# A change to a kernel

A Trainium2 kernel in raw Bass. Each change is traced through the code before it is run; then its result is given, and at the end why.

## The inputs

From the reference program:

~~~python
kernel_name = 'mk_decoder_preln_d1_seqx_r4_af1ab0'
~~~

The reference program's inputs, by name, type and shape:

~~~text
x: float32 [2, 512, 1024]
ctx_4096: float32 [2, 1024, 1024]
L0_attn_w_qkv: float32 [1536, 1024]
L0_attn_b_qkv: float32 [1536]
L0_attn_w_o: float32 [1024, 1024]
L0_attn_b_o: float32 [1024]
L0_xattn_x1_scale: float32 [1]
L0_xattn_x1_zp: float32 [1]
L0_xattn_x2_scale: float32 [1]
L0_xattn_x2_zp: float32 [1]
L0_ffn_W_org: float32 [1024, 1024]
L0_ffn_lora_down: float32 [8, 1024, 64]
L0_ffn_lora_up: float32 [8, 64, 1024]
L0_ffn_lora_keys: float32 [8, 128]
L0_ffn_Wq: float32 [128, 1024]
~~~

## The kernel

This version passes the check below. Parts that the changes do not touch are left out, as marked.

~~~python
from contextlib import ExitStack
import concourse.bass as bass
from concourse import mybir
F32 = mybir.dt.float32
F32R = mybir.dt.float32r
BF16 = mybir.dt.bfloat16
I32 = mybir.dt.int32
ALU = mybir.AluOpType
ACT = mybir.ActivationFunctionType
AX_X = mybir.AxisListType.X
P = 128
B, S, D = 2, 512, 1024
HD = 32
NH, NKV = 32, 8
GROUP = NH // NKV
NT = S // P
KD = D // P
CHUNKS = NKV // 2
QW = 2 * GROUP * HD
KW = 2 * HD
CW = QW + 2 * KW
NW = 512
NN = D // NW
# ... lines 24 to 26 left out
KCTX = 1024 // P
EPS = 1e-5
SCALE = HD ** -0.5
ROUTE_SCALE = 128 ** -0.5
MASKED = -1e20
RSQRT_SEED = float(0x5F3759DF)
ROUND = 12582912.0
HALF_RANGE = 128.0
# ... lines 35 to 40 stand in the diff
        self.value = {}
        self.owner = {}
        self.waited = {e: {} for e in self.queue}
    def issue(self, engine, call, after=(), signal=None, by=1):
        for token in after:
            if token is None:
                continue
            name, value = token
            if self.waited[engine].get(name, 0) < value:
                self.waited[engine][name] = value
                self.queue[engine].append(("wait", name, value))
        self.queue[engine].append(("do", call, signal, by))
        if signal is None:
            return None
        assert self.owner.setdefault(signal, engine) == engine
        self.value[signal] = self.value.get(signal, 0) + by
        return signal, self.value[signal]
    def replay(self, engine, handle, semaphores):
        for item in self.queue[engine]:
            if item[0] == "wait":
                handle.wait_ge(semaphores[item[1]], item[2])
            else:
                _, call, signal, by = item
                instruction = call(handle)
                if signal is not None:
                    instruction.then_inc(semaphores[signal], by)
def decoder_layer(nc, x, ctx_kv, w_qkv, b_qkv, w_o, b_o, w_org, lora_down, lora_up, keys, w_q,
                  quant, rope, ident, ident_b, mask_b, out):
    prog = Program()
    with ExitStack() as stack:
        def sb(name, shape, dt=F32):
            return stack.enter_context(nc.sbuf_tensor(name, shape, dt))
        def bank(name):
            return stack.enter_context(nc.psum_tensor(name, [P, 512], F32))
# ... lines 75 to 107 stand in the diff
        inv_scale = sb("inv_scale", [P, 4])
        shift = sb("shift", [P, 4])
        scale12 = sb("scale12", [P, 1])
        row_corr = sb("row_corr", [P, NT])
        stats = sb("stats", [P, 2, 6])
        mean_var = sb("mean_var", [P, 2])
# ... lines 114 to 125 left out
        pv_bank = bank("pv")
        dense_bank = [bank("dense0"), bank("dense1")]
        misc_bank = bank("misc")
        ready = {}
        issue = prog.issue
        def load(dst, src, name):
            ready[name] = issue("sync", lambda e: e.dma_start(dst, src), signal=f"dma_{name}", by=16)
        load(ident_sb[:, :], ident, "ident")
        def load_constants():
            load(rope_sb[:, :, :, :], rope.rearrange("(t p) a j -> p t a j", p=P), "rope")
            load(identb_sb[:, :], ident_b, "identb")
            load(mask_sb[:, :], mask_b, "mask")
# ... lines 138 to 145 stand in the diff
                                                      ALU.mult), signal="v_const")
            ready["quant_sb"] = issue("vector", lambda e: e.tensor_scalar(
                shift[:, :], quant_sb[:, :], -1.0, HALF_RANGE, ALU.mult, ALU.add), signal="v_const")
        pieces = []
        piece_ready = {}
        piece_used = {}
        stage_ready = {}
# ... lines 153 to 161 left out
        def fetch_piece():
            p = at["dma"]
            _, source, width = pieces[p]
# ... lines 165 to 171 left out
        def prepare_piece():
            p = at["prep"]
            kind, _, width = pieces[p]
            raw = stage[:, p % STAGE_SLOTS, 0:width]
            hi, lo = slot_hi(p, 0, width), slot_lo(p, 0, width)
            free = piece_used.get(p - W_SLOTS)
            if kind == "split":
                t = issue("scalar", lambda e: e.activation(hi, raw, ACT.Copy),
                          after=[stage_ready[p], free], signal="a_whi")
                eng = "gpsimd" if p % 3 == 1 else "vector"
# ... lines 182 to 189 stand in the diff
            while True:
                p, q = at["dma"], at["prep"]
                if p < len(pieces) and (p < STAGE_SLOTS or p - STAGE_SLOTS in stage_free):
                    fetch_piece()
                elif q < p and (q < W_SLOTS or q - W_SLOTS in piece_used):
                    prepare_piece()
                else:
                    break
        def quantise(eng, signal, raw, dst, which, after):
            t = issue(eng, lambda e: e.tensor_scalar(raw, raw, inv_scale[:, which:which + 1],
                                                     quant_sb[:, which + 1:which + 2], ALU.mult, ALU.add),
                      after=after, signal=signal)
            t = issue(eng, lambda e: e.tensor_scalar(raw, raw, 0.0, 255.0, ALU.max, ALU.min),
                      after=[t], signal=signal)
            return issue(eng, lambda e: e.tensor_scalar(dst, raw, ROUND, -(ROUND + HALF_RANGE),
                                                        ALU.add, ALU.add), after=[t], signal=signal)
        dense = []
# ... lines 207 to 217 stand in the diff
            t0 = step(lambda e: e.bn_stats(stats[:, 0, :], src[:, 0:512]), after)
            t1 = step(lambda e: e.bn_stats(stats[:, 1, :], src[:, 512:1024]), [t0])
            t = step(lambda e: e.bn_aggr(mean_var[:, :], stats[:, :, :]), [t1])
            t = step(lambda e: e.tensor_scalar(ve, mean_var[:, 1:2], EPS, None, ALU.add), [t])
            t = step(lambda e: e.tensor_scalar(vh, ve, -0.5, None, ALU.mult), [t])
            t = step(lambda e: e.tensor_scalar(ln_i[:, 0:1], ve.bitcast(I32), 1, None,
                                               ALU.logical_shift_right), [t])
            t = step(lambda e: e.tensor_scalar(ln_i[:, 1:2], ln_i[:, 0:1], -1.0, RSQRT_SEED,
                                               ALU.mult, ALU.add), [t])
            guess = ln_i[:, 1:2].bitcast(F32)
            for n in range(3):
# ... lines 229 to 244 stand in the diff
            done = issue("scalar", lambda e: e.activation(hi, src, ACT.Copy), after=[token], signal="a_xt")
            if parts == 2:
                done = issue("vector", lambda e: e.tensor_tensor(lo, src, hi.bitcast(F32), ALU.subtract),
                             after=[done], signal="v_xt")
            return misc_read(done)
        def gemm(count, kts, width, pids, moving_is_weight, act, needs, finish, passes=3, sum_first=False):
            tiles = ([-1] if sum_first else []) + list(range(count))
            for n in tiles:
                for k in range(kts):
                    def fn(n=n, k=k):
                        if k == 0:
                            dense_turn[0] ^= 1
                        turn = dense_turn[0]
# ... lines 258 to 279 left out
                        if n == tiles[-1]:
                            piece_used[p] = token
                            pump()
                        if k == kts - 1:
                            dense_free[turn] = finish(n, dst, token)
                    npass = 1 if n < 0 else passes
# ... lines 286 to 309 stand in the diff
            for dst, u, v in ((re_cos, re, cos), (im_sin, im, sin), (re_sin, re, sin), (im_cos, im, cos)):
                token = issue("gpsimd", lambda e, dst=dst, u=u, v=v: e.tensor_tensor(dst, u, v, ALU.mult),
                              after=[biased, ready["rope"], ready.get("rotated")], signal="g_rope")
            issue("gpsimd", lambda e: e.tensor_tensor(re, re_cos, im_sin, ALU.subtract),
                  after=[token], signal="g_rope")
            ready["rotated"] = issue("gpsimd", lambda e: e.tensor_tensor(im, re_sin, im_cos, ALU.add),
                                     signal="g_rope")
            return ready["rotated"]
        def project(n):
            b, c = divmod(n, CHUNKS)
            buf = n % 2
            pids = [add_piece("split", w_qkv[c, k * P:(k + 1) * P, :], CW) for k in range(KD)]
            last = 2 * (n - 2) + 1
# ... lines 323 to 334 stand in the diff
                ready[("qkv", n, t)] = t_last
                return done
            src_t = act_t[NORM_T[b]]
            gemm(NT, KD, CW, pids, True, lambda t, k, part: src_t[:, part, k, t * P:(t + 1) * P],
                 lambda t, k: [("norm1", b, t)] + (slot_read if k == KD - 1 else []), finish)
        def out_project(b):
            def start():
                prev = [ready[("xres_free", 1, t)] if b == 0 else ready[("stored", 0, t, NN - 1)] for t in range(NT)]
# ... lines 343 to 353 stand in the diff
            dense.append((0, need, start))
            src_t = act_t[ATTN_T[b]]
            for nb in range(NN):
                pids = [add_piece("split", w_o[k * P:(k + 1) * P, nb * NW:(nb + 1) * NW], NW)
                        for k in range(KD)]
                def finish(t, src, token, nb=nb):
                    dst = xres[:, t, nb * NW:(nb + 1) * NW]
# ... lines 361 to 395 stand in the diff
                            misc_bank[:, 0:2], dst[:, 0, k, t * P:(t + 1) * P], ones_r[:, 0:2],
                            start=(k == 0), stop=(k == KD - 1)),
                            after=[ready[("norm2", b, t)], ready["ones"]],
                            signal="t_small" if k == KD - 1 else None)
# ... lines 400 to 405 left out
                    misc_read(a)
                    ready[("row_corr", b, t)] = issue("vector", lambda e: e.tensor_tensor(
                        row_corr[:, t:t + 1], row_corr[:, t:t + 1], shift[:, 3:4], ALU.mult),
                        after=[a], signal="v_small")
# ... lines 410 to 423 stand in the diff
                pids = [add_piece("quantise", ctx_kv[b, k * P:(k + 1) * P, nb * NW:(nb + 1) * NW], NW)
                        for k in range(KCTX)]
# ... lines 426 to 452 stand in the diff
                pids = [add_piece("split", w_org[k * P:(k + 1) * P, nb * NW:(nb + 1) * NW], NW)
                        for k in range(KD)]
                def finish(t, src, token, nb=nb):
                    dst = xres[:, t, nb * NW:(nb + 1) * NW]
                    ready[("base", b, t, nb)] = issue(
                        "vector", lambda e: e.tensor_tensor(dst, src[:, :], dst, ALU.add),
                        after=[token, ready[("normed3", b, t)]], signal="v_res")
# ... lines 460 to 465 stand in the diff
                return issue("vector", call, after=after, signal="v_route")
            def mean():
                t = v(lambda e: e.tensor_reduce(mean_t[:, :], tok_sum[:, :, :].rearrange("p t k -> p k t"),
                                                AX_X, ALU.add), [ready[("tok_sum", b, NT - 1)]])
                t = v(lambda e: e.tensor_scalar(mean_t[:, :], mean_t[:, :], 1.0 / S, None, ALU.mult), [t])
# ... lines 471 to 491 left out
            def weigh():
# ... lines 493 to 498 left out
                t = misc_read(issue("scalar", lambda e: e.activation(
                    coef[:, 0, :], misc_bank[:, 0:E], ACT.Exp, bias=soft[:, 1:2], scale=ROUTE_SCALE,
                    accum_out=soft[:, 2:3]), after=[t], signal="a_route"))
# ... lines 502 to 509 left out
            def finish_down(m, src, token):
                hi, lo = lora_t[:, 0, m, :], lora_t[:, 1, m, :]
                c = coef_rows[:, m:m + 1]
                done = issue("scalar", lambda e: e.activation(hi, src[:, :], ACT.Copy, scale=c),
# ... lines 514 to 521 left out
            for nb in range(NN):
                pids = [add_piece("split", lora_up[k * P:(k + 1) * P, nb * NW:(nb + 1) * NW], NW)
                        for k in range(KR)]
                def finish(t, src, token, nb=nb):
                    dst = xres[:, t, nb * NW:(nb + 1) * NW]
                    done = issue("vector", lambda e: e.tensor_tensor(dst, src[:, :], dst, ALU.add),
# ... lines 528 to 532 left out
                gemm(NT, KR, NW, pids, True, lambda t, k, part: lora_t[:, part, k, t * P:(t + 1) * P],
                     lambda t, k: [("lora", b, k)], finish)
        attention = []
        score_free = [None, None]
        probt_free = [None, None]
# ... lines 538 to 544 stand in the diff
            def split(parts, slot, src, heads, layout):
                shape = [P, heads, 2, HD]
                wide = src.rearrange("p (h d) -> p h d", d=HD).unsqueeze(2).to_broadcast(shape)
                if layout == "hlhl":
                    v4 = parts[:, slot, 0:heads, :, :].rearrange("p h (two part) d -> p h two part d", part=2)
                    hi, lo = v4[:, :, :, 0, :], v4[:, :, :, 1, :]
# ... lines 551 to 558 stand in the diff
                if gl == 0:
                    t = split(k_parts, i % 2, qkv[:, buf, i, QW:QW + KW], 2, "hhll")
                    ready[("k_parts", n, i)] = t
                t = split(q_parts, i % 2, qkv[:, buf, i, gl * P:(gl + 1) * P], GROUP, "hlhl")
                ready[("q_parts", gi, i)] = t
            def turn():
                if gl == 0:
                    for h in range(2):
                        token = issue("tensor", lambda e, h=h: e.transpose(
                            misc_bank[:, h * P:(h + 1) * P],
                            k_parts[:, i % 2, h, :, :].rearrange("p a d -> p (a d)"), ident_sb[:, :]),
                            after=[ready[("k_parts", n, i)], misc_free[0], ready["ident"]],
                            signal="t_heads" if h == 1 else None)
                    heads_t_free[("k", i % 2)] = token
                    ready[("k_t", n, i)] = misc_read(issue("vector", lambda e: e.tensor_copy(
                        k_t[:, buf, :, i * P:(i + 1) * P],
                        misc_bank[:, 0:2 * P].rearrange("p (h c) -> p h c", h=2)),
                        after=[token], signal="v_kt"))
                for h in range(GROUP):
                    token = issue("tensor", lambda e, h=h: e.transpose(
                        misc_bank[:, h * P:(h + 1) * P],
                        q_parts[:, i % 2, h, :, :].rearrange("p a d -> p (a d)"), ident_sb[:, :]),
                        after=[ready[("q_parts", gi, i)], misc_free[0], ready["ident"]],
                        signal="t_heads" if h == GROUP - 1 else None)
                heads_t_free[("q", i % 2)] = token
                ready[("q_t", gi, i)] = misc_read(issue("scalar", lambda e: e.activation(
                    q_t[:, :, i * P:(i + 1) * P],
                    misc_bank[:, :].rearrange("p (h c) -> p h c", h=GROUP), ACT.Copy),
                    after=[token], signal="a_qt"))
            return (0, [("qkv", n, i)], prepare), (330, [("q_parts", gi, i)], turn)
        def scores(gi, i, h):
            n, gl = divmod(gi, 2)
            buf, u, length = n % 2, (gi * NT + i) * GROUP + h, (i + 1) * P
            dst, col, s = score_bank[u % 2], i * GROUP + h, u % P_SLOTS
            def fn():
                issue("tensor", lambda e: e.matmul(dst[:, 0:length], q_t[:, h, i * P:length],
                                                   k_t[:, buf, gl, 0:length], start=True, stop=False),
                      after=[ready[("q_t", gi, i)], ready[("k_t", n, i)], score_free[u % 2]])
                t = issue("tensor", lambda e: e.matmul(dst[:, length - P:length], identb_sb[:, :], mask_sb[:, :],
                                                       start=False, stop=True),
                          after=[ready["identb"], ready["mask"]], signal="t_score")
# ... lines 600 to 611 stand in the diff
        def turn_probabilities(gi, i, h):
            u = (gi * NT + i) * GROUP + h
            s, dst, length = u % P_SLOTS, probt_bank[u % 2], (i + 1) * P
            def fn():
                for j in range(i + 1):
                    t = issue("tensor", lambda e, j=j: e.transpose(
                        dst[:, j * P:(j + 1) * P], prob[:, s, j * P:(j + 1) * P], ident_sb[:, :]),
# ... lines 619 to 634 stand in the diff
                    for h in range(GROUP):
                        after = [ready[("probt", gi, i, h)], ready[("biased", n, j)]]
                        if i == 0:
# ... lines 638 to 657 stand in the diff
            dst = act_t[ATTN_T[b]]
            def fn():
                for i in range(NT):
                    t = issue("tensor", lambda e, i=i: e.transpose(
# ... lines 662 to 711 stand in the diff
        project(1)
        project(2)
        def reload_for_batch_1():
            for t in range(NT):
                load_x(1, t, [ready[("xres_free", 0, t)]], ("x", 1, t))
# ... lines 717 to 759 left out
        semaphores = {name: stack.enter_context(nc.semaphore(name)) for name in prog.value}
        block = stack.enter_context(nc.Block())
        @block.sync
        def _(e):
            prog.replay("sync", e, semaphores)
            for name, value in final:
                e.wait_ge(semaphores[name], value)
        @block.scalar
        def _(e):
            prog.replay("scalar", e, semaphores)
        @block.vector
        def _(e):
            prog.replay("vector", e, semaphores)
        @block.gpsimd
        def _(e):
            prog.replay("gpsimd", e, semaphores)
        @block.tensor
        def _(e):
            prog.replay("tensor", e, semaphores)
def kernel(x, ctx_4096, L0_attn_w_qkv, L0_attn_b_qkv, L0_attn_w_o, L0_attn_b_o, L0_xattn_x1_scale,
# ... lines 780 to 787 left out
    for c in range(CHUNKS):
        for h in range(2 * GROUP * c, 2 * GROUP * (c + 1)):
            rows.append(h * HD + halves)
        for g in (2 * c, 2 * c + 1):
            rows.append(D + g * HD + halves)
        for g in (2 * c, 2 * c + 1):
            rows.append(D + NKV * HD + g * HD + np.arange(HD))
    rows = np.concatenate(rows)
    w_qkv = np.asarray(L0_attn_w_qkv)[rows].reshape(CHUNKS, CW, D).transpose(0, 2, 1)
# ... lines 797 to 804 stand in the diff
        "w_o": np.asarray(L0_attn_w_o).T, "b_o": np.asarray(L0_attn_b_o).reshape(1, D),
        "w_org": np.asarray(L0_ffn_W_org).T,
        "lora_down": np.asarray(L0_ffn_lora_down).transpose(1, 0, 2).reshape(D, ER),
        "lora_up": np.asarray(L0_ffn_lora_up).reshape(ER, D),
        "keys": np.asarray(L0_ffn_lora_keys).T, "w_q": np.asarray(L0_ffn_Wq).T,
# ... lines 810 to 816 left out
    for name, a in arrays.items():
        feeds[f"in_{name}"] = np.ascontiguousarray(a)
        args.append(nc.dram_tensor(f"in_{name}", a.shape, mybir.dt.from_np(a.dtype), kind="ExternalInput").ap())
    args.append(nc.dram_tensor("out_y", (B, S, D), F32, kind="ExternalOutput").ap())
# ... lines 821 to 823 left out
~~~

## The check

Each version is built for the chip and then run in the instruction-level simulator with its race detector on. The run must end, and the outputs must be finite and agree with the reference within bounds. A version can fail by a data race, a semaphore race, a deadlock, NaN or inf, wrong values, a read of memory that it has not written, or a refusal by the build. The simulator fills memory that was never written with NaN and refuses most reads of bytes that still belong to an earlier tile. The race detector takes semaphore waits and drains, with what follows from them, as order. Queue order serves between TensorE's matmuls and transposes, except in the row-tile case below; on another engine it does not order a compute instruction's write after an earlier compute instruction's read, whatever the distance. It also counts as data races, when nothing orders them, two engines on one PSUM bank and 32-partition quadrant, reads included; two matmuls from different row tiles of one tiling mode into one bank and quadrant; and two Pool instructions in which different Q7 cores both read or both write the same 16 partitions, the cores being counted from each operand's start partition. A wait on an engine's compute instruction covers its earlier compute instructions. Most reads of SBUF or PSUM bytes last written under another tensor's name are refused, padding included.

## Change 1, to the kernel above

~~~diff
--- before.py
+++ after.py
@@ -35,6 +35,8 @@
 W_SLOTS = 8
 STAGE_SLOTS = 4
 P_SLOTS = 3
+TURN_LAG, VALUE_LAG = 2, 1
+PROBT_SLOTS = 6
 class Program:
     def __init__(self):
         self.queue = {e: [] for e in ("sync", "scalar", "vector", "gpsimd", "tensor")}
@@ -75,33 +77,30 @@
         act_t = [sb(f"act_t{i}", [P, 2, KD, S], F32R) for i in range(3)]
         NORM_T, ATTN_T, FFN_T, LORA_T = (0, 2), (1, 0), (1, 1), (2, 2)
         xres = sb("xres", [P, NT, D])
-        xnorm = sb("xnorm", [P, D])
+        xnorm = sb("xnorm", [P, 2, D])
         w_hi = sb("w_hi", [P, W_SLOTS, NW], F32R)
         w_lo = sb("w_lo", [P, W_SLOTS, NW], F32R)
         stage = sb("stage", [P, STAGE_SLOTS, NW])
         qkv = sb("qkv", [P, 2, NT, CW])
-        bias = sb("bias", [P, 2, CW])
+        bias = sb("bias", [P, CW])
         rope_tmp = sb("rope_tmp", [P, 4, QW // 2])
         q_parts = sb("q_parts", [P, 2, GROUP, 4, HD])
         k_parts = sb("k_parts", [P, 2, 2, 4, HD])
         q_t = sb("q_t", [P, GROUP, S], F32R)
         k_t = sb("k_t", [P, 2, 2, S], F32R)
         prob = sb("prob", [P, P_SLOTS, S])
-        prob_t = sb("prob_t", [P, GROUP, S])
+        prob_t = sb("prob_t", [P, PROBT_SLOTS, S])
         neg_max = sb("neg_max", [P, 2, NT * GROUP])
-        neg_max_s = sb("neg_max_s", [P, 2, NT * GROUP])
         row_sum = sb("row_sum", [P, 2, NT * GROUP])
         inv_sum = sb("inv_sum", [P, NT * GROUP])
         inv_wide = sb("inv_wide", [P, NT, GROUP, HD])
-        inv_t = sb("inv_t", [P, S])
-        attn = sb("attn", [P, S])
-        cross = sb("cross", [P, NW])
-        ctx_sum = sb("ctx_sum", [P, NW])
-        rope_sb = sb("rope_sb", [P, NT, 2, HD // 2])
+        attn = inv_wide[:, :, :, :].rearrange("p i h d -> p (i h d)")
+        ctx_sum = rope_tmp[:, :, :].rearrange("p a c -> p (a c)")
+        rope_sb = sb("rope_sb", [P, NT, 4, HD // 2])
         ident_sb = sb("ident_sb", [P, P])
         identb_sb = sb("identb_sb", [P, P], BF16)
         mask_sb = sb("mask_sb", [P, P], BF16)
-        ones = sb("ones", [P, P])
+        ones = sb("ones", [P, 1])
         ones_r = sb("ones_r", [P, P], F32R)
         keys_sb = sb("keys_sb", [P, E])
         quant_sb = sb("quant_sb", [P, 4])
@@ -138,8 +137,7 @@
             load(keys_sb[:, :], keys, "keys")
             load(quant_sb[:, :], quant.to_broadcast([P, 4]) if quant.shape[0] == 1 else quant, "quant")
             issue("vector", lambda e: e.memset(ones[:, :], 1.0), signal="v_const")
-            ready["ones"] = issue("vector", lambda e: e.tensor_copy(ones_r[:, :], ones[:, :]),
-                                  after=[("v_const", prog.value["v_const"])], signal="v_const")
+            ready["ones"] = issue("vector", lambda e: e.memset(ones_r[:, :].bitcast(F32), 1.0), signal="v_const")
             issue("vector", lambda e: e.reciprocal(inv_scale[:, :], quant_sb[:, :]),
                   after=[ready["quant"]], signal="v_const")
             issue("vector", lambda e: e.tensor_tensor(scale12[:, :], quant_sb[:, 0:1], quant_sb[:, 2:3],
@@ -182,8 +180,7 @@
                 t = issue(eng, lambda e: e.tensor_tensor(lo, raw, hi.bitcast(F32), ALU.subtract),
                           after=[t, stage_ready[p], free], signal=f"{eng[0]}_wlo")
             else:
-                q = quantise("vector", "v_qctx", raw, hi, 2, [stage_ready[p], free, ready["quant_sb"]])
-                t = q
+                t = quantise("vector", "v_qctx", raw, hi, 2, [stage_ready[p], free, ready["quant_sb"]])
             piece_ready[p] = stage_free[p] = t
             at["prep"] += 1
         def pump():
@@ -207,11 +204,12 @@
         dense_free = [None, None]
         dense_turn = [0]
         misc_free = [None]
-        xnorm_free = [None]
+        xnorm_free = [None, None]
+        turned = [None]
         def misc_read(token):
             misc_free[0] = token
             return token
-        def layer_norm(src, after):
+        def layer_norm(src, dst, after):
             def step(call, after=()):
                 return issue("vector", call, after=after, signal="v_ln")
             ve, vh, y, a = (ln_s[:, i:i + 1] for i in range(4))
@@ -229,16 +227,15 @@
                 g = guess if n == 0 else y
                 t = step(lambda e, g=g: e.scalar_tensor_tensor(a, g, vh, g, ALU.mult, ALU.mult), [t])
                 t = step(lambda e, g=g: e.scalar_tensor_tensor(y, a, 1.5, g, ALU.add, ALU.mult), [t])
-            return step(lambda e: e.tensor_scalar(xnorm[:, :], src, mean_var[:, 0:1], y,
-                                                  ALU.subtract, ALU.mult), [t, xnorm_free[0]])
-        def transpose_out(dst, t, half, normed, parts):
+            return step(lambda e: e.tensor_scalar(dst, src, mean_var[:, 0:1], y,
+                                                  ALU.subtract, ALU.mult), [t])
+        def transpose_out(src_tile, dst, t, half, normed, parts):
             for j in range(4):
                 k = 4 * half + j
                 token = issue("tensor", lambda e, j=j, k=k: e.transpose(
-                    misc_bank[:, j * P:(j + 1) * P], xnorm[:, k * P:(k + 1) * P], ident_sb[:, :]),
+                    misc_bank[:, j * P:(j + 1) * P], src_tile[:, k * P:(k + 1) * P], ident_sb[:, :]),
                     after=[normed, misc_free[0], ready["ident"]], signal="t_xt" if j == 3 else None)
-            if half:
-                xnorm_free[0] = token
+            turned[0] = token
             src = misc_bank[:, :].rearrange("p (k c) -> p k c", k=4)
             hi = dst[:, 0, 4 * half:4 * half + 4, t * P:(t + 1) * P]
             lo = dst[:, 1, 4 * half:4 * half + 4, t * P:(t + 1) * P]
@@ -286,24 +283,28 @@
                     dense.append((npass * (width if moving_is_weight else S) / 2.4,
                                   list(needs(n, k)), fn))
         def norm_inputs(b):
+            def norm(t):
+                ready[("normed1", b, t)] = layer_norm(xres[:, t, :], xres[:, t, :], [ready[("x", b, t)]])
+                pump()
+            def turn(t):
+                for half in range(2):
+                    ready[("norm1", b, t)] = transpose_out(
+                        xres[:, t, :], act_t[NORM_T[b]], t, half, ready[("normed1", b, t)], 2)
+                ready[("xres_free", b, t)] = turned[0]
+                pump()
             for t in range(NT):
-                def fn(t=t):
-                    tile = xres[:, t, :]
-                    loaded = ready[("x", b, t)]
-                    normed = layer_norm(tile, [loaded])
-                    ready[("xres_free", b, t)] = normed
-                    for half in range(2):
-                        ready[("norm1", b, t)] = transpose_out(act_t[NORM_T[b]], t, half, normed, 2)
-                    pump()
-                dense.append((450, [("x", b, t)], fn))
+                dense.append((10, [("x", b, t)], lambda t=t: norm(t)))
+            for t in range(NT):
+                dense.append((900, [("normed1", b, t)], lambda t=t: turn(t)))
         def load_x(b, t, free, key):
             ready[key] = issue("sync", lambda e: e.dma_start(xres[:, t, :], x[b, t * P:(t + 1) * P, :]),
                                after=free, signal=f"dma_x{t}", by=16)
         def rotate(buf, t, first, heads, biased):
             part = qkv[:, buf, t, first:first + heads * HD].rearrange("p (h r j) -> p h r j", r=2, j=HD // 2)
             shape = [P, heads, HD // 2]
-            cos = rope_sb[:, t, 0, :].unsqueeze(1).to_broadcast(shape)
-            sin = rope_sb[:, t, 1, :].unsqueeze(1).to_broadcast(shape)
+            scaled = 2 if first == 0 else 0
+            cos = rope_sb[:, t, scaled, :].unsqueeze(1).to_broadcast(shape)
+            sin = rope_sb[:, t, scaled + 1, :].unsqueeze(1).to_broadcast(shape)
             re, im = part[:, :, 0, :], part[:, :, 1, :]
             re_cos, im_sin, re_sin, im_cos = (
                 rope_tmp[:, i, 0:heads * HD // 2].rearrange("p (h j) -> p h j", h=heads) for i in range(4))
@@ -323,12 +324,12 @@
             slot_read = [("q_parts", last, NT - 1), ("pv", last, NT - 1)] if n >= 2 else []
             def start():
                 ready[("bias", n)] = issue(
-                    "sync", lambda e: e.dma_start(bias[:, buf, :], b_qkv[c:c + 1, :].to_broadcast([P, CW])),
-                    after=[ready.get(("biased", n - 2, NT - 1))], signal=f"dma_bias{buf}", by=16)
+                    "sync", lambda e: e.dma_start(bias[:, :], b_qkv[c:c + 1, :].to_broadcast([P, CW])),
+                    after=[ready.get(("biased", n - 1, NT - 1))], signal="dma_bias", by=16)
             dense.append((0, [], start))
             def finish(t, src, token):
                 dst = qkv[:, buf, t, :]
-                done = issue("vector", lambda e: e.tensor_tensor(dst, src[:, 0:CW], bias[:, buf, :], ALU.add),
+                done = issue("vector", lambda e: e.tensor_tensor(dst, src[:, 0:CW], bias[:, :], ALU.add),
                              after=[token, ready[("bias", n)]] + [ready[x] for x in slot_read], signal="v_qkv")
                 ready[("biased", n, t)] = done
                 t_last = rotate(buf, t, QW, 2, rotate(buf, t, 0, 2 * GROUP, done))
@@ -343,11 +344,11 @@
                 for t in range(NT):
                     free = [prev[t]] + ([ready[("stored", 0, t, 0)]] if b else [])
                     load_x(b, t, free, ("x_again", b, t))
-                bo = issue("sync", lambda e: e.dma_start(xnorm[:, :], b_o.to_broadcast([P, D])),
+                bo = issue("sync", lambda e: e.dma_start(xnorm[:, 0, :], b_o.to_broadcast([P, D])),
                            after=[xnorm_free[0]], signal="dma_bo", by=16)
                 for t in range(NT):
                     ready[("x_bias", b, t)] = issue("gpsimd", lambda e, t=t: e.tensor_tensor(
-                        xres[:, t, :], xres[:, t, :], xnorm[:, :], ALU.add),
+                        xres[:, t, :], xres[:, t, :], xnorm[:, 0, :], ALU.add),
                         after=[bo, ready[("x_again", b, t)]], signal="g_xbias")
                 xnorm_free[0] = ready[("x_bias", b, NT - 1)]
             need = [("xres_free", 1, t) for t in range(NT)] if b == 0 else [("stored", 0, NT - 1, NN - 1)]
@@ -361,35 +362,25 @@
                     done = issue("vector", lambda e: e.tensor_tensor(dst, src[:, :], dst, ALU.add),
                                  after=[token, ready[("x_bias", b, t)]], signal="v_res")
                     if nb == NN - 1:
-                        normed = layer_norm(xres[:, t, :], [done])
-                        normed = quantise("vector", "v_qx", xnorm[:, :], xnorm[:, :], 0,
-                                          [normed, ready["quant_sb"]])
+                        tile = xnorm[:, t % 2, :]
+                        normed = layer_norm(xres[:, t, :], tile, [done, xnorm_free[t % 2]])
+                        normed = quantise("vector", "v_qx", tile, tile, 0, [normed, ready["quant_sb"]])
                         ready[("normed2", b, t)] = normed
                     return done
                 gemm(NT, KD, NW, pids, True, lambda t, k, part: src_t[:, part, k, t * P:(t + 1) * P],
                      lambda t, k: [("attn", b, k)], finish)
-                if nb == NN - 1:
-                    insert_after_tiles(b, 2, KD, NT)
-        def insert_after_tiles(b, which, kts, count):
-            base = len(dense) - kts * count
-            steps = dense[base:]
-            del dense[base:]
-            late = []
-            for i, s in enumerate(steps):
-                dense.append(s)
-                t, k = divmod(i, kts)
-                if k == kts - 1:
-                    late.append((i + kts - 2, t))
-                while late and late[0][0] <= i:
-                    dense.append(transposes_step(b, late.pop(0)[1], which))
-            for _, t in late:
-                dense.append(transposes_step(b, t, which))
+            base = len(dense) - KD * NT
+            for t in range(NT - 1):
+                dense.insert(base + KD * (t + 2) + t, transposes_step(b, t, 2))
         def transposes_step(b, t, which):
             def fn():
                 dst = act_t[FFN_T[b]]
                 normed = ready[(f"normed{which}", b, t)]
+                tile = xnorm[:, t % 2, :]
                 for half in range(2):
-                    ready[(f"norm{which}", b, t)] = transpose_out(dst, t, half, normed, 1 if which == 2 else 2)
+                    ready[(f"norm{which}", b, t)] = transpose_out(tile, dst, t, half, normed,
+                                                                  1 if which == 2 else 2)
+                xnorm_free[t % 2] = turned[0]
                 if which == 2:
                     for k in range(KD):
                         token = issue("tensor", lambda e, k=k: e.matmul(
@@ -410,14 +401,17 @@
                 else:
                     for k in range(KD):
                         token = issue("tensor", lambda e, k=k: e.matmul(
-                            misc_bank[:, k:k + 1], xnorm[:, k * P:(k + 1) * P], ones[:, 0:1],
+                            misc_bank[:, k:k + 1], tile[:, k * P:(k + 1) * P], ones[:, 0:1],
                             start=True, stop=True), after=[normed, misc_free[0]],
                             signal="t_small" if k == KD - 1 else None)
-                    xnorm_free[0] = token
+                    xnorm_free[t % 2] = token
                     ready[("tok_sum", b, t)] = misc_read(issue("vector", lambda e: e.tensor_copy(
                         tok_sum[:, t, :], misc_bank[:, 0:KD]),
                         after=[token, ready.get(("mean", b - 1))], signal="v_small"))
             return (1100, [(f"normed{which}", b, t)], fn)
+        def third_norm(b, t):
+            ready[("normed3", b, t)] = layer_norm(xres[:, t, :], xnorm[:, t % 2, :],
+                                                  [ready[("cross", b, t, NN - 1)], xnorm_free[t % 2]])
         def cross_product(b):
             src_t = act_t[FFN_T[b]]
             for nb in range(NN):
@@ -426,27 +420,26 @@
                 def finish(t, src, token, nb=nb):
                     if t < 0:
                         ready[("ctx_sum", b, nb)] = issue("vector", lambda e: e.tensor_scalar(
-                            ctx_sum[:, :], src[:, :], shift[:, 1:2], None, ALU.mult),
-                            after=[token, ready["quant_sb"], ready.get(("cross_read",))], signal="v_cross")
+                            ctx_sum, src[:, :], shift[:, 1:2], None, ALU.mult),
+                            after=[token, ready["quant_sb"], ready["rotated"], ready.get(("cross_read",))], signal="v_cross")
                         return ready[("ctx_sum", b, nb)]
                     done = issue("vector", lambda e: e.scalar_tensor_tensor(
-                        cross[:, :], src[:, :], row_corr[:, t:t + 1], ctx_sum[:, :], ALU.add, ALU.add),
-                        after=[token, ready[("row_corr", b, t)], ready[("ctx_sum", b, nb)],
-                               ready.get("cross_free")], signal="v_cross")
+                        src[:, :], src[:, :], row_corr[:, t:t + 1], ctx_sum, ALU.add, ALU.add),
+                        after=[token, ready[("row_corr", b, t)], ready[("ctx_sum", b, nb)]], signal="v_cross")
                     ready[("cross_read",)] = done
                     dst = xres[:, t, nb * NW:(nb + 1) * NW]
-                    ready["cross_free"] = ready[("cross", b, t, nb)] = issue(
+                    ready[("cross", b, t, nb)] = issue(
                         "vector", lambda e: e.scalar_tensor_tensor(
-                            dst, cross[:, :], scale12[:, 0:1], dst, ALU.mult, ALU.add),
+                            dst, src[:, :], scale12[:, 0:1], dst, ALU.mult, ALU.add),
                         after=[done], signal="v_cross")
-                    if nb == NN - 1:
-                        ready[("normed3", b, t)] = layer_norm(xres[:, t, :], [ready["cross_free"]])
-                    return done
+                    if nb == NN - 1 and t < 2:
+                        third_norm(b, t)
+                    return ready[("cross", b, t, nb)]
                 gemm(NT, KCTX, NW, pids, True, lambda t, k, part: src_t[:, part, k, t * P:(t + 1) * P],
                      lambda t, k: ["ones"] + ([("norm2", b, t)] if t >= 0 else []),
                      finish, passes=1, sum_first=True)
-                if nb == NN - 1:
-                    insert_after_tiles(b, 3, KCTX, NT)
+                if nb == 0:
+                    dense.insert(len(dense) - KCTX, transposes_step(b, NT - 1, 2))
         def feed_forward(b):
             src_t, lora_t = act_t[FFN_T[b]], act_t[LORA_T[b]]
             for nb in range(NN):
@@ -460,6 +453,15 @@
                     return ready[("base", b, t, nb)]
                 gemm(NT, KD, NW, pids, True, lambda t, k, part: src_t[:, part, k, t * P:(t + 1) * P],
                      lambda t, k: [("norm3", b, t)], finish)
+                if nb == 0:
+                    base = len(dense) - KD * NT
+                    for t in range(NT):
+                        turn = transposes_step(b, t, 3)
+                        def fn(t=t, turn=turn[2]):
+                            turn()
+                            if t + 2 < NT:
+                                third_norm(b, t + 2)
+                        dense.insert(base + (KD + 1) * t, (turn[0], turn[1], fn))
             wq_pieces = [add_piece("split", w_q.rearrange("(k p) c -> p k c", p=P)[:, 4 * j:4 * j + 4, :], NW)
                          for j in range(2)]
             def v(call, after=()):
@@ -538,7 +540,6 @@
         prob_free = [None] * P_SLOTS
         heads_t_free = {}
         pv_free = [None]
-        pv_done = [None]
         def build_heads(gi, i):
             n, gl = divmod(gi, 2)
             buf = n % 2
@@ -551,8 +552,8 @@
                 else:
                     hi, lo = parts[:, slot, 0:heads, 0:2, :], parts[:, slot, 0:heads, 2:4, :]
                 name = "q" if layout == "hlhl" else "k"
-                a = issue("gpsimd", lambda e: e.tensor_copy(hi.bitcast(F32R), wide),
-                          after=[ready[("qkv", n, i)], heads_t_free.get((name, slot))], signal="g_split")
+                a = issue("scalar", lambda e: e.activation(hi.bitcast(F32R), wide, ACT.Copy),
+                          after=[ready[("qkv", n, i)], heads_t_free.get((name, slot))], signal="a_split")
                 return issue("gpsimd", lambda e: e.tensor_tensor(lo.bitcast(F32R), wide, hi, ALU.subtract),
                              after=[a], signal="g_split")
             def prepare():
@@ -600,12 +601,9 @@
                 t = issue("vector", lambda e: e.tensor_reduce(
                     neg_max[:, gi % 2, col:col + 1], dst[:, 0:length], AX_X, ALU.max, negate=True),
                     after=[t], signal="v_max")
-                t = issue("gpsimd", lambda e: e.tensor_scalar(
-                    neg_max_s[:, gi % 2, col:col + 1], neg_max[:, gi % 2, col:col + 1], SCALE, None, ALU.mult),
-                    after=[t], signal="g_max")
                 t = issue("scalar", lambda e: e.activation(
-                    prob[:, s, 0:length], dst[:, 0:length], ACT.Exp, bias=neg_max_s[:, gi % 2, col:col + 1],
-                    scale=SCALE, accum_out=row_sum[:, gi % 2, col:col + 1]),
+                    prob[:, s, 0:length], dst[:, 0:length], ACT.Exp, bias=neg_max[:, gi % 2, col:col + 1],
+                    accum_out=row_sum[:, gi % 2, col:col + 1]),
                     after=[t, prob_free[s], ready.get(("inv_sum", gi - 2))], signal="a_exp")
                 ready[("exp", gi, i, h)] = score_free[u % 2] = t
             return ((length + P) / 2.4, [("q_t", gi, i), ("k_t", n, i)], fn)
@@ -619,16 +617,19 @@
                         after=[ready[("exp", gi, i, h)], probt_free[u % 2]],
                         signal="t_probt" if j == i else None)
                 prob_free[s] = t
-                if u % 4 == 3:
-                    t = issue("scalar", lambda e: e.activation(prob_t[:, h, 0:length], dst[:, 0:length], ACT.Copy),
-                              after=[t, pv_done[0]], signal="a_probt")
+                row = prob_t[:, u % PROBT_SLOTS, 0:length]
+                free = ready[("pv", *units[u - PROBT_SLOTS][0:2])] if u >= PROBT_SLOTS else None
+                if u % 4 == 1:
+                    t = issue("scalar", lambda e: e.activation(row, dst[:, 0:length], ACT.Copy),
+                              after=[t, free], signal="a_probt")
                 else:
-                    t = issue("vector", lambda e: e.tensor_copy(prob_t[:, h, 0:length], dst[:, 0:length]),
-                              after=[t, pv_done[0]], signal="v_probt")
+                    t = issue("vector", lambda e: e.tensor_copy(row, dst[:, 0:length]),
+                              after=[t, free], signal="v_probt")
                 ready[("probt", gi, i, h)] = probt_free[u % 2] = t
             return (length / 2.4, [("exp", gi, i, h)], fn)
         def values(gi, i):
             n, gl = divmod(gi, 2)
+            u = (gi * NT + i) * GROUP
             def fn():
                 a = QW + KW + gl * HD
                 for j in range(i + 1):
@@ -638,20 +639,21 @@
                             after.append(pv_free[0])
                         t = issue("tensor", lambda e, j=j, h=h: e.matmul(
                             pv_bank[h * HD:(h + 1) * HD, i * P:(i + 1) * P],
-                            qkv[:, n % 2, j, a:a + HD], prob_t[:, h, j * P:(j + 1) * P],
+                            qkv[:, n % 2, j, a:a + HD],
+                            prob_t[:, (u + h) % PROBT_SLOTS, j * P:(j + 1) * P],
                             start=(j == 0), stop=(j == i)),
                             after=after, signal="t_pv" if (j == i and h == GROUP - 1) else None)
-                pv_done[0] = ready[("pv", gi, i)] = t
+                ready[("pv", gi, i)] = t
             return ((i + 1) * P * 4 / 2.4 * 1.1, [("probt", gi, i, GROUP - 1)], fn)
         def invert_sums(gi):
             def fn():
                 t = issue("vector", lambda e: e.reciprocal(inv_sum[:, :], row_sum[:, gi % 2, :]),
                           after=[ready[("exp", gi, NT - 1, GROUP - 1)], ready.get("inv_wide")], signal="v_inv")
                 ready[("inv_sum", gi)] = t
-                ready["inv_wide"] = issue("gpsimd", lambda e: e.tensor_copy(
+                ready["inv_wide"] = issue("scalar", lambda e: e.activation(
                     inv_wide[:, :, :, :].rearrange("p i h d -> p (i h) d"),
-                    inv_sum[:, :].unsqueeze(2).to_broadcast([P, NT * GROUP, HD])),
-                    after=[t, ready.get("inv_turned")], signal="g_inv")
+                    inv_sum[:, :].unsqueeze(2).to_broadcast([P, NT * GROUP, HD]), ACT.Copy),
+                    after=[t, ready.get("attn_split")], signal="a_wide")
             return (0, [("exp", gi, NT - 1, GROUP - 1)], fn)
         def normalise(gi):
             b, g = divmod(gi, NKV)
@@ -662,50 +664,42 @@
                         misc_bank[:, i * P:(i + 1) * P],
                         inv_wide[:, i, :, :].rearrange("p h d -> p (h d)"), ident_sb[:, :]),
                         after=[ready["inv_wide"], misc_free[0]], signal="t_inv" if i == NT - 1 else None)
-                ready["inv_turned"] = t
-                t = misc_read(issue("scalar", lambda e: e.activation(inv_t[:, :], misc_bank[:, :], ACT.Copy),
-                                    after=[t, ready.get("attn_made")], signal="a_inv"))
-                t = issue("vector", lambda e: e.tensor_tensor(attn[:, :], pv_bank[:, :], inv_t[:, :], ALU.mult),
-                          after=[t, ready[("pv", gi, NT - 1)], ready.get("attn_split")], signal="v_attn")
-                ready["attn_made"] = pv_free[0] = t
-                t = issue("scalar", lambda e: e.activation(dst[:, 0, g, :], attn[:, :], ACT.Copy),
+                t = misc_read(issue("scalar", lambda e: e.activation(attn, misc_bank[:, :], ACT.Copy),
+                                    after=[t], signal="a_inv"))
+                t = issue("vector", lambda e: e.tensor_tensor(attn, pv_bank[:, :], attn, ALU.mult),
+                          after=[t, ready[("pv", gi, NT - 1)]], signal="v_attn")
+                pv_free[0] = t
+                t = issue("scalar", lambda e: e.activation(dst[:, 0, g, :], attn, ACT.Copy),
                           after=[t], signal="a_attn")
                 ready["attn_split"] = ready[("attn", b, g)] = issue(
-                    "gpsimd", lambda e: e.tensor_tensor(dst[:, 1, g, :], attn[:, :],
+                    "gpsimd", lambda e: e.tensor_tensor(dst[:, 1, g, :], attn,
                                                         dst[:, 0, g, :].bitcast(F32), ALU.subtract),
                     after=[t], signal="g_attn")
             return (220, [("pv", gi, NT - 1)], fn)
         groups = B * NKV
+        units = [(gi, i, h) for gi in range(groups) for i in range(NT) for h in range(GROUP)]
         for i in range(NT):
             attention.extend(build_heads(0, i))
-        units = [(gi, i, h) for gi in range(groups) for i in range(NT) for h in range(GROUP)]
-        LAG = 2
-        pending_turn = []
-        for u, (gi, i, h) in enumerate(units + [None] * (LAG + 1)) if False else enumerate(units):
-            attention.append(scores(gi, i, h))
-            if h == 1 and gi + 1 < groups and i > 0:
-                pending_turn.append(build_heads(gi + 1, i - 1))
-                attention.append(pending_turn[-1][0])
-            if h == 3 and pending_turn:
-                attention.append(pending_turn.pop(0)[1])
-            if u >= LAG:
-                pg, pi, ph = units[u - LAG]
-                attention.append(turn_probabilities(pg, pi, ph))
-                if ph == GROUP - 1:
-                    attention.append(values(pg, pi))
-                    if pi == NT - 1:
-                        attention.append(normalise(pg))
-                if ph == GROUP - 2 and pi == NT - 1:
-                    attention.append(invert_sums(pg))
-            if h == GROUP - 1 and i == NT - 1 and gi + 1 < groups:
-                last = build_heads(gi + 1, NT - 1)
-                attention.extend(last)
-        for pg, pi, ph in units[-LAG:]:
-            attention.append(turn_probabilities(pg, pi, ph))
-            if ph == GROUP - 2:
-                attention.append(invert_sums(pg))
-        attention.append(values(groups - 1, NT - 1))
-        attention.append(normalise(groups - 1))
+        for u in range(len(units) + TURN_LAG + VALUE_LAG):
+            if u < len(units):
+                gi, i, h = units[u]
+                attention.append(scores(gi, i, h))
+                if gi + 1 < groups:
+                    if h == 1:
+                        attention.append(build_heads(gi + 1, i)[0])
+                    if h == GROUP - 1:
+                        attention.append(build_heads(gi + 1, i)[1])
+            if 0 <= u - TURN_LAG < len(units):
+                gi, i, h = units[u - TURN_LAG]
+                attention.append(turn_probabilities(gi, i, h))
+                if (i, h) == (NT - 1, GROUP - 2):
+                    attention.append(invert_sums(gi))
+            if u >= TURN_LAG + VALUE_LAG:
+                gi, i, h = units[u - TURN_LAG - VALUE_LAG]
+                if h == GROUP - 1:
+                    attention.append(values(gi, i))
+                    if i == NT - 1:
+                        attention.append(normalise(gi))
         norm_inputs(0)
         project(0)
         lead = len(dense)
@@ -797,8 +791,9 @@
     b_qkv = np.asarray(L0_attn_b_qkv)[rows].reshape(CHUNKS, CW)
     inv_freq = (1.0 / np.float32(10000.0) ** (np.arange(0, HD, 2, dtype=np.float32) / np.float32(HD))).astype(np.float32)
     angle = np.arange(S, dtype=np.float32)[:, None] * inv_freq[None, :]
-    rope = np.zeros((S, 2, HD // 2), np.float32)
+    rope = np.zeros((S, 4, HD // 2), np.float32)
     rope[:, 0], rope[:, 1] = np.cos(angle), np.sin(angle)
+    rope[:, 2:4] = rope[:, 0:2] * np.float32(SCALE)
     mask = np.where(np.tril(np.ones((P, P), bool)), 0.0, MASKED).astype(ml_dtypes.bfloat16)
     arrays = {
         "x": np.asarray(x), "ctx_kv": np.asarray(ctx_4096), "w_qkv": w_qkv, "b_qkv": b_qkv,
~~~

### Trace

1. Hunks in order.
 - Constants: TURN_LAG 2, VALUE_LAG 1, PROBT_SLOTS 6.
 - Allocation: `xnorm` gets two slots, `bias` one, `prob_t` six; `neg_max_s`, `inv_t` and `cross` go; `attn` views `inv_wide`, `ctx_sum` views `rope_tmp`; `rope_sb` has four rows; `ones` is [P,1].
 - `ones_r` is a memset through an F32 bitcast.
 - `xnorm_free` is per slot; `turned` is new; `layer_norm` takes `dst`.
 - `norm_inputs` normalises `xres` in place.
 - `rotate` uses scaled rope rows for q; bias uses one semaphore `dma_bias`.
 - The `xnorm` schedule for norms 2 and 3 is rebuilt, with `third_norm`; cross works in place in PSUM.
 - `split` hi and the `inv_wide` copy move to ScalarE; the score scaling step is removed.
 - `prob_t` is a ring; `normalise` is in place; the attention list is rebuilt; rope is filled on the host.

2. Space, bytes per partition. Growth: `xnorm` 4096, `prob_t` 4096, rope 512, total 8704. Savings: bias 1536, `inv_t`, `attn`, `cross` and `ctx_sum` 8192, `neg_max_s` 128, `ones` 508, total 10364. Net is 1660 less.

3. `ones_r` is written with 1.0 as fp32 bits, exact in the narrower format. `ones` is memset just before it on VectorE, and the token of the second covers the first. The printed reader takes `ones[:, 0:1]`, which fits.

4. Does four `layer_norm` calls in a row race on `stats` and `mean_var`? Norm 1's first `bn_stats` writes `stats[:,0,:]`, read by norm 0's `bn_aggr`; a later step of norm 0 had waited on that. `bn_aggr` of norm 1 writes `mean_var`, read by norm 0's last step. It waits on t1, and `bn_stats` 1 waited on t0; a wait on t0 covers the earlier last step of norm 0. `y` is covered the same way.

5. In place on `xres`: transposes wait `normed1`; `xres_free` is `turned[0]`, the t_xt token of half 1. The reload DMA waits for it, so both the VectorE write and the TensorE reads are done. The residual is reloaded by `x_again`, so nothing needs the raw x afterwards.

6. `xnorm` slots in `out_project`. Inserts go to base+16 (t=0), base+25 (t=1), base+34 (t=2); tile 2 occupies base+17..24 and tile 3 base+26..33. `finish(2)` therefore sees `xnorm_free[0]` from the turn of 0, and `finish(3)` sees slot 1 from the turn of 1. `layer_norm` puts that wait on its first step, ahead of the `dst` write on the same queue. The b_o DMA into slot 0 waits `xnorm_free[0]`, and tile 0 waits `x_bias` of t=3.
 Those turns overwrite `act_t[1]`, which for b=0 is also the attention input. Only columns of a tile already multiplied in nb=1 are written, and the copy waits a transpose queued after those matmuls.

7. The turn of t=3 is inserted 8 entries before the end of cross nb=0, before tile 3, which needs `("norm2",b,3)`. `row_corr` of t=3 exists by that finish. `third_norm(b,0)` and `(b,1)` run in nb=1, after the turns of 2 and 3. In `feed_forward` the turns are at base, base+9, base+18, base+27; turn 0 then issues `third_norm(b,2)` with the small-matmul token of slot 0, turn 1 the one for 3. The add into `xres` of tile 2 looks up `normed3` of 2, already set.

8. `ctx_sum` on `rope_tmp`: 4*128 = 512 elements, one tensor name. The write waits `ready["rotated"]`. Can a later rotate overwrite it before the cross reads? No rotate comes later: `rotate` is called only in `project`, and every `project` stands before `cross_product(0)` in dense order. Second nb waits `cross_read`. Clean.

9. Cross in PSUM: fp32 output to PSUM with one PSUM tensor input and one SBUF input. The Trainium skill's PSUM page allows 4-byte VectorE writes and one PSUM tensor input. The second op waits `done`; the returned token is the last reader, so the dense bank is not reused early.

10. Bias: DMA n waits `("biased", n-1, 3)`, the last reader. One transfer is in flight at a time, since that reader waited the previous 16. No shared-count race.

11. Scaling: q rows use rope*SCALE (`first == 0`), k uses rows 0 and 1 (`first == QW`). Scores arrive scaled, so exp with bias `neg_max` equals the old form; the mask stays hugely negative. `neg_max[gi%2]` overwrite: VectorE waits t_score, which waited the exp of unit u-2, covering group gi-2.

12. `split`: ScalarE hi waits qkv and `heads_t_free`; Pool lo waits hi. The qkv slot reuse waits `q_parts`, whose Pool token followed the ScalarE read. Prepare is at h==1, turn at h==3, so slot i%2 always has the turn of i-2 issued. `q_t` is single-buffered: turn (gi+1, i) follows scores (gi, i, 3), and its copy waits a transpose later on TensorE, so all readers of column block i are done.

13. `prob_t` ring. Unit v is turned at step v+2; the tile holding v-6 ends at v-3 at the latest and its values run by step v, so the key exists. First trips v=0..5 take None. Unit 6 takes slot 0 and waits pv(0,0). Middle: v=21 waits unit 15's tile, values at step 18. Last: v=255 waits unit 249's tile, ending 251, values at 254, turn at 257. Reads use (u+h)%6, the same numbering. The alternating ScalarE and VectorE writers are ordered through pv.

14. `inv_wide`/`attn`: wide copy waits `attn_split`; the transposes wait a_wide; a_inv overwrites after t_inv; VectorE multiplies in place after a_inv and pv; ScalarE copies; Pool subtracts. The next wide copy waits that Pool token, which covers every stage, the removed `inv_turned` too. `invert_sums` at lag 2 on h=2 has exp h=3 of the same tile already issued. `normalise(gi)` at step 16gi+18 precedes `values(gi+1,0)` at 16gi+22, so `pv_free` is current.

15. Deadlock: each token waited on was issued earlier in one program order, so no wait cycle arises. Could `("qkv", 4, 0)`, now needed at group 7, i=0, hang the emission? The old list needed it at i=1 of the same group, before out_project(0) could start, so project(4) is already ahead. The interleaver is left out and is not guessed at.

16. Weighing: no fault was met. The riskiest access is the `prob_t` ring overwrite, closed by `free = ready[("pv", *units[u - PROBT_SLOTS][0:2])]`; next is `ctx_sum` over `rope_tmp`, closed by `ready["rotated"]`. A pass is forecast, with residual doubt in the left-out scheduler.

Verdict before the run: it passes the check (chance of passing: 85 in 100).

### Result

The version passed the check.

## Why change 1 passed

A near version failed with a data race:

~~~text
RaceCondition: Single-core race (core 0)
WRITE(xnorm) without proper synchronization with prior op READ(xnorm) which is PE instruction #2863, but this WRITE is only synchronized with PE instructions through #2846.
Prior Instruction I-10025 :  PE Matmult wait:S[a_qt]>=54 out=[dt.float32@misc_set:[[512, 128], [1, 128]]] in=[dt.float32@ident_sb_set:[[128, 128], [1, 128]], dt.float32@xnorm_set:[[2048, 128], [1, 128]]] start_tensor_calc=True stop_tensor_calc=True is_transpose=True tile_size=(128, 128) tile_position=(0, 0) 
[cut]
~~~

From that version to this one:

~~~diff
--- before.py
+++ after.py
@@ -410,4 +410,7 @@
                         after=[token, ready.get(("mean", b - 1))], signal="v_small"))
             return (1100, [(f"normed{which}", b, t)], fn)
+        def third_norm(b, t):
+            ready[("normed3", b, t)] = layer_norm(xres[:, t, :], xnorm[:, t % 2, :],
+                                                  [ready[("cross", b, t, NN - 1)], xnorm_free[t % 2]])
         def cross_product(b):
             src_t = act_t[FFN_T[b]]
@@ -430,7 +433,6 @@
                             dst, src[:, :], scale12[:, 0:1], dst, ALU.mult, ALU.add),
                         after=[done], signal="v_cross")
-                    if nb == NN - 1:
-                        ready[("normed3", b, t)] = layer_norm(xres[:, t, :], xnorm[:, t % 2, :],
-                                                              [ready[("cross", b, t, nb)], xnorm_free[t % 2]])
+                    if nb == NN - 1 and t < 2:
+                        third_norm(b, t)
                     return ready[("cross", b, t, nb)]
                 gemm(NT, KCTX, NW, pids, True, lambda t, k, part: src_t[:, part, k, t * P:(t + 1) * P],
@@ -455,5 +457,10 @@
                     base = len(dense) - KD * NT
                     for t in range(NT):
-                        dense.insert(base + (KD + 1) * t, transposes_step(b, t, 3))
+                        turn = transposes_step(b, t, 3)
+                        def fn(t=t, turn=turn[2]):
+                            turn()
+                            if t + 2 < NT:
+                                third_norm(b, t + 2)
+                        dense.insert(base + (KD + 1) * t, (turn[0], turn[1], fn))
             wq_pieces = [add_piece("split", w_q.rearrange("(k p) c -> p k c", p=P)[:, 4 * j:4 * j + 4, :], NW)
                          for j in range(2)]
~~~

The tightest place is the third norm. Four token tiles share the two slots `xnorm[:, t % 2, :]`, and their transposes now sit in `feed_forward`, after all of `cross_product`. Tile 2 may be written to slot 0 only after tile 0's transposes and `ones` matmuls have read it; tile 3 and slot 1 are the same case.

The wait `xnorm_free[t % 2]` is looked up when the step is emitted, so emission order decides which read it names. Here `if nb == NN - 1 and t < 2` emits only tiles 0 and 1 in the cross finish. The new `fn` calls `turn()` first and then `third_norm(b, t + 2)`, so the lookup returns the `t_small` token of the turn just issued, later than all its reads.

The near version called `layer_norm` there for all four tiles. For tiles 2 and 3 the token was still that of the second norm's turn, and nothing ordered the write after the new transposes. The message fits: a write to `xnorm` against an `is_transpose` read, PE instruction #2863, with the write ordered only through #2846. The writer is not named; it is likely the final `tensor_scalar` of tile 2 or 3. The deciding rule is the task's race rule, that one engine's write after another engine's read of the same bytes needs order from semaphore waits and drains, with what follows from them, applied to emission order in the code.

The trace in hindsight. The forecast was right. Step 7 decided it: turns at base, base+9, base+18 and base+27, with turn 0 issuing `third_norm(b,2)` on the small-matmul token of slot 0. The near version had the turns at the same places; what it lacked was the issue of `third_norm(b, t + 2)` after the turn of t. Step 16 named the `prob_t` ring as the riskiest access, while the near failure lay in the `xnorm` slots; the ring counts recompute correctly (unit 255 turned at step 257, values of units 248 to 251 at step 254). Step 15 rested on the left-out interleaver and on an assumed place of project(4); the pass settles that doubt for the simulator. Chip behaviour was not run.

To carry over. When consumers of a rotating buffer are moved later in the emission order, check for each refill that the free token it looks up already belongs to the last read of the data it overwrites, not to the previous use of that slot.
